# A change to a kernel

A Trainium2 kernel in raw Bass. Each change is traced through the code before it is run; then its result is given, and at the end why.

## The inputs

From the reference program:

~~~python
kernel_name = 'mk_gnn_ffn_d1_gnn_r16_ef57d3'
~~~

The reference program's inputs, by name, type and shape:

~~~text
x: float32 [3125, 256]
src: int32 [53125]
dst: int32 [53125]
edge_type_8: int32 [53125]
L0_gnn_weight: float32 [8, 256, 256]
L0_gnn_bias: float32 [256]
L0_ffn_gate_w: float32 [256, 16]
L0_ffn_gate_b: float32 [16]
L0_ffn_w1: float32 [16, 256, 512]
L0_ffn_w2: float32 [16, 256, 512]
L0_ffn_w3: float32 [16, 512, 256]
~~~

## The kernel

This version passes the check below. Parts that the changes do not touch are left out, as marked.

~~~python
from contextlib import ExitStack
import concourse.bass as bass
from concourse import mybir
F32 = mybir.dt.float32
F32R = mybir.dt.float32r
F16 = mybir.dt.float16
I32 = mybir.dt.int32
ALU = mybir.AluOpType
ACT = mybir.ActivationFunctionType
AX = mybir.AxisListType
P = 128
NODES, DIM, RELS = 3125, 256, 8
EDGES = 53125
EXPERTS, HIDDEN = 16, 512
EPS = 1e-5
KT = DIM // P
HT = HIDDEN // P
TP = 125
TILES = NODES // TP
XN = 6
LOAD = 5
X_LOADS = TILES // LOAD
SPREAD = ((0, 112), (112, TP))
CE = 125
CHUNKS = EDGES // CE
TC = CHUNKS // TILES
GROUPS = ((0, 3), (3, 6), (6, 9), (9, 12), (12, 15), (15, 17))
NG = len(GROUPS)
HALF = NG // 2
GC = 3
EQ, EJ = 85, CHUNKS // 85
HOT = NG
HOT_AHEAD = 3
WIN = 32
KEYS = WIN * RELS
SPAN = 280
MAX_OFF = SPAN - WIN
TK = TP * RELS
BK = SPAN * RELS
GEN_W = 5
GEN_N = TP // GEN_W
SCALE = 2.0 ** 11
LOWEST = -3.0e38
NEVER = -30000.0
RO = RELS * DIM
QW = 512
PAIRS = 2 * NODES
SLOT_TILES = (PAIRS + EXPERTS * P) // P
SLOTS = SLOT_TILES * P
AHEAD = 3
OCT = 8
HALF_OCT = OCT // 2
OCTS = -(-(SLOT_TILES + AHEAD) // OCT)
XS_TILES = OCTS * OCT
ZT = 7
W12 = 2 * KT * HIDDEN
W3 = HT * DIM
YR = 2 * (W12 + W3) // DIM
LAST_PAIRS = 2
FIRST_PART = 21
HOT_TILES = 18
MID_TOKEN = TILES // 2 * TP
E_STEP = 32
# ... lines 64 to 66 left out
def build(nc, x, src, dst, etype, w_rel, b_rel, gate_w, gate_b, w1, w2, w3, out):
    x_tab = nc.dram_tensor("x_tab", (NODES, 2 * DIM), F16, kind="Internal").ap()
    x2_tab = nc.dram_tensor("x2_tab", (NODES, DIM), F32, kind="Internal").ap()
    xs_tab = nc.dram_tensor("xs_tab", (XS_TILES * P, DIM), F32, kind="Internal").ap()
    y_tab = nc.dram_tensor("y_tab", (SLOTS, DIM), F32, kind="Internal").ap()
    with ExitStack() as ctx:
        def sb(name, shape, dt=F32):
            return ctx.enter_context(nc.sbuf_tensor(name, shape, dt))
        def sem(name):
            return ctx.enter_context(nc.semaphore(name))
        ident = sb("ident", [P, P])
        ones = sb("ones", [P, P])
        before = sb("before", [P, P], F16)
# ... lines 80 to 119 left out
        TG = [1, TILES, NG]
# ... lines 121 to 140 left out
        TE = [TP, TILES, EXPERTS]
        ET = [TP, EXPERTS, TILES]
# ... lines 143 to 156 left out
        EE = [TP, EXPERTS, EXPERTS]
# ... lines 158 to 177 left out
        t_rank = sb("t_rank", [1, EXPERTS])
# ... lines 179 to 190 left out
        xsT = operands[:, 0:2 * DIM].rearrange("p (h k n) -> p h k n", h=2, k=KT)
        hidT = operands[:, 2 * DIM:2 * DIM + 2 * HIDDEN].rearrange("p (h k n) -> p h k n", h=2, k=HT)
        hot_room = hot[0:TP, :, :, :].rearrange("p g c k -> p (g c k)")
        got_room = got[0:TP, :, :].rearrange("p c d -> p (c d)")
        got_hots = 2 * (TILES - HOT_TILES) * P
        slot_hot = got_room[:, got_hots:got_hots + 2 * TILES * SLOT_TILES].rearrange("p (n h) -> p n h", h=SLOT_TILES)
        token = sb("token", [P, XS_TILES], I32)
        first_idx = sb("first_idx", [P, 2], I32)
        oct_idx = sb("oct_idx", [P, OCT], I32)
        oct_f = sb("oct_f", [1, EXPERTS])
        oct_r = sb("oct_r", [1, EXPERTS], I32)
        oct_end = sb("oct_end", [1, EXPERTS], I32)
        xg = x_sb[:, 0:OCT, :]
        low_hi = sb("low_hi", [TP, 2, TILES])
# ... lines 205 to 209 left out
        half_f = sb("half_f", [1, 1])
        pairs_i = sb("pairs_i", [1, 1], I32)
        early_i = sb("early_i", [1, 1], I32)
# ... lines 213 to 218 left out
        xs = ffn[:, 2 * HIDDEN + DIM:2 * HIDDEN + 3 * DIM].rearrange("p (s d) -> p s d", s=2)
        ps = ctx.enter_context(nc.psum_tensor("ps", [P, 8, QW], F32))
# ... lines 221 to 291 left out
        token_done = sem("token_done")
        oct_ready = sem("oct_ready")
        oct_got = [sem(f"oct_got{n}") for n in range(2)]
        xs_stored = sem("xs_stored")
        raw_in = [sem(f"raw_in{k}") for k in range(2)]
        first_high = sem("first_high")
        silu_loaded = sem("silu_loaded")
        split_high = sem("split_high")
        split12 = sem("split12")
        split3 = sem("split3")
        slot_free = sem("slot_free")
        xs_first = [sem(f"xs_first{n}") for n in range(2)]
        xs_in = [sem(f"xs_in{n}") for n in range(2)]
        xs_turned = sem("xs_turned")
        xsT_high = sem("xsT_high")
        xsT_ready = sem("xsT_ready")
        up1_done = sem("up1_done")
        up2_done = sem("up2_done")
# ... lines 310 to 323 left out
        WIN_BANK, MSG_BANK, T_BANK, GATE_BANK = (0, 1, 2, 5, 6, 7), 3, 4, 4
        UP_BANK, XS_BANK, HID_BANK, Y_BANK = 0, 2, 3, 4
        SUM_BANK = (5, 6, 7, 0, 1, 2)
        CHOICE_STEPS = 6
        SWEEP_STEPS = 2 * CHOICE_STEPS + 7
        RANK_BANK, LATE_BANK, CODE_BANK, INV_BANK = 0, 2, 6, 5
        tab_stores = -(-SLOT_TILES // ZT)
        def bc(ap, shape, axis):
            return ap.unsqueeze(axis).to_broadcast(shape)
        def buffer(i, n0, n1):
            return sums[:, bass.ds(i % 2, 1), :, :, n0:n1].rearrange("p a k r n -> p (a k r) n")
        def low_hot(k, t):
            n = (t if t < HOT_TILES else t - HOT_TILES) * 2 + k
            return (hot_room if t < HOT_TILES else got_room)[:, n * P:(n + 1) * P]
        rank_at = ps[0:TP, RANK_BANK, 0:FIRST_PART * EXPERTS].rearrange("p (t e) -> p t e", e=EXPERTS)
        late_at = ps[0:TP, LATE_BANK, 0:(TILES + 1 - FIRST_PART) * EXPERTS].rearrange("p (t e) -> p t e", e=EXPERTS)
        def node_tile(i, b, single):
            return nc.s_assert_within(i * single + b, 0, TILES - 1,
                                      skip_runtime_bounds_check_because="single is zero in general sweeps, b in a single one")
        @block.sync
        def _(sp):
            for n in range(X_LOADS):
                if n == 2:
                    for hbm, rows in ((dst, e_dst), (etype, e_typ), (src, e_src)):
                        sp.dma_start(rows, hbm.rearrange("(q e) -> q e", q=EQ)).then_inc(edges_in, 16)
                t0, t1 = n * LOAD, (n + 1) * LOAD
                rows = x[t0 * TP:t1 * TP, :].rearrange("(t p) d -> p t d", p=TP)
                for p0, p1 in SPREAD:
                    sp.dma_start(acc[p0:p1, t0:t1, :], rows[p0:p1, :, :]).then_inc(batch_moved[n], 16)
            sp.dma_start(bias[:, :], b_rel.rearrange("(a d) -> a d", a=1).to_broadcast([P, DIM])).then_inc(small_in, 16)
            sp.dma_start(gw_sb[:, :, :], gate_w.rearrange("(k p) e -> p k e", p=P)).then_inc(small_in, 16)
            sp.dma_start(gb_sb[:, :], gate_b.rearrange("(a d) -> a d", a=1).to_broadcast([P, EXPERTS])).then_inc(small_in, 16)
            sp.dma_start(w_raw, w_rel.rearrange("r (a p) i -> p (r a) i", p=P)).then_inc(w_in, 16)
            for n in range(X_LOADS):
# ... lines 358 to 360 left out
                for p0, p1 in SPREAD:
                    sp.dma_start(rows[p0:p1, :, :], got[p0:p1, c0:c0 + LOAD, :]).then_inc(batch_moved[n], 16)
            sp.wait_ge(zeros_set, 1)
            for n in range(tab_stores):
# ... lines 365 to 368 left out
            def load_expert(i, k, e):
                for hbm, at, n in ((w1, 0, KT), (w2, W12 // 2, KT), (w3, W12, HT)):
                    cols = W3 if hbm is w3 else W12 // 2
                    place = raw[:, k, at:at + cols].rearrange("p (k n) -> p k n", k=n)
                    sp.dma_start(place, hbm[bass.ds(e, 1), :, :].rearrange("a (k p) n -> p (a k) n", p=P)).then_inc(raw_in[k], 16)
            sp.wait_ge(counts_ready, 5)
            visits = sp.value_load(n_visits[0:1, 0:1], min_val=TILES, max_val=TILES * TILES * GEN_W)
            most = TILES * TILES * GEN_W
            before = sp.snap(visits // most * (most - TILES), min_val=0, max_val=most - TILES)
            for n in range(X_LOADS):
# ... lines 379 to 382 left out
                for p0, p1 in SPREAD:
                    sp.dma_start(rows[p0:p1, :, :], x_sb[p0:p1, t0:t1, :]).then_inc(x2_stored, 16)
            sp.wait_ge(tail_clear, visits + 1)
            sp.sem_inc(tiles_begun, 1)
# ... lines 387 to 390 left out
            def store_oct(q):
                for n in range(2):
                    sp.wait_ge(oct_got[n], (q + 1) * HALF_OCT * 16)
                    sp.sem_inc(tiles_begun, 1)
                    sp.dma_start(xs_tab[bass.ds((q * 2 + n) * HALF_OCT * P, HALF_OCT * P), :].rearrange("(t p) d -> p t d", p=P),
                                 xg[:, n * HALF_OCT:(n + 1) * HALF_OCT, :]).then_inc(xs_stored, 16)
                    sp.wait_ge(xs_stored, (q * 2 + n + 2) * 16)
                    sp.sem_inc(tiles_begun, 1)
            sp.sem_inc(xs_stored, 16)
# ... lines 400 to 419 left out
        def _(pool):
            nc.gpsimd.memset(ident[:, :], 0.0).then_inc(pool_const, 1)
            nc.gpsimd.memset(ones[:, :], 1.0).then_inc(pool_const, 1)
            nc.gpsimd.memset(ones_h[:, :], 1.0).then_inc(pool_const, 1)
            pool.wait_ge(pool_const, 3)
            nc.gpsimd.affine_select(out=ident[:, :], in_=ident[:, :], compare_op=ALU.not_equal, fill=1.0, base=0,
                                    pattern=[[-1, P]], channel_multiplier=1).then_inc(const_ready, 1)
            nc.gpsimd.affine_select(out=before[:, :], in_=ones_h[:, :], compare_op=ALU.is_gt, fill=0.0, base=0,
                                    pattern=[[1, P]], channel_multiplier=-1).then_inc(const_ready, 1)
            nc.gpsimd.iota(iota_i[:, :], pattern=[[1, KEYS]], base=0, channel_multiplier=0).then_inc(iota_ready, 1)
            nc.gpsimd.iota(tile_i[:, :, :], pattern=[[1, TILES], [0, NG]], base=0, channel_multiplier=0).then_inc(iota_ready, 1)
            nc.gpsimd.iota(token_i[:, 0:2 * TILES], pattern=[[0, 2], [1, TILES]], base=-(TILES // 2), channel_multiplier=0).then_inc(iota_ready, 1)
            nc.gpsimd.iota(token_i[:, 2 * TILES:], pattern=[[0, 1]], base=0, channel_multiplier=1).then_inc(iota_ready, 1)
            nc.gpsimd.memset(ffn[:, :], 0.0).then_inc(zeros_set, 1)
            nc.gpsimd.memset(logit[:, :, :], 0.0).then_inc(acc_init, 1)
            def gather_turn(n):
                for g, (c0, c1) in enumerate(GROUPS):
                    pool.wait_ge(idx_ready, n * NG + g + 1)
                    pool.sem_inc(gathers_begun, 1)
                    for c in range(c0, c1):
                        nc.gpsimd.indirect_dma_start(
                            got[:, c, :], None, x_tab,
                            bass.IndirectOffsetOnAxis(ap=idx[:, c:c + 1], axis=0)).then_inc(gathered[c], 16)
            for n in range(X_LOADS):
                pool.wait_ge(batch_moved[n], 4 * 16)
# ... lines 445 to 449 left out
            def split_expert(i, k, used):
                e = i * 2 + k
                pool.wait_ge(raw_in[k], (i + 1) * 48)
                for n, (at, cols, free, from_one, done) in enumerate(((0, W12, up2_done, 0, split12), (W12, W3, y_done, 1, split3))):
# ... lines 454 to 458 left out
                    high = part[:, 2 * k, at:at + cols]
                    nc.gpsimd.tensor_scalar(high, whole, 1.0, 0.0, ALU.mult, ALU.add).then_inc(split_high, 1)
                    pool.wait_ge(split_high, (e - 2) * 2 + n + 1)
                    nc.gpsimd.tensor_tensor(part[:, 2 * k + 1, at:at + cols], whole, high.bitcast(F32),
                                            ALU.subtract).then_inc(done, 1)
            def gather_oct(q):
                pool.wait_ge(xs_stored, (q * 2 + 1) * 16)
                pool.sem_inc(slot_free, 1)
                nc.gpsimd.tensor_copy(oct_idx[:, :], token[:, bass.ds(q * OCT, OCT)]).then_inc(oct_ready, 1)
                pool.wait_ge(oct_ready, q + 1)
                pool.sem_inc(slot_free, 1)
                for u in range(OCT):
                    nc.gpsimd.indirect_dma_start(
                        xg[:, u, :], None, x2_tab,
                        bass.IndirectOffsetOnAxis(ap=oct_idx[:, u:u + 1], axis=0)).then_inc(oct_got[u // HALF_OCT], 16)
            pool.wait_ge(token_done, 2)
            pool.wait_ge(tabs_zeroed, tab_stores * 16)
            pool.wait_ge(x2_stored, 2 * X_LOADS * 16)
            for u in range(2):
                nc.gpsimd.indirect_dma_start(
                    xs[:, u, :], None, x2_tab,
                    bass.IndirectOffsetOnAxis(ap=first_idx[:, u:u + 1], axis=0)).then_inc(xs_first[u], 16)
            gather_oct(0)
            pool.wait_ge(owner_done, 4)
            with pool.Fori(1, EXPERTS // 2) as i:
                for k in range(2):
                    begin = pool.value_load(oct_end[0:1, bass.ds(i * 2 + k - 1, 1)], min_val=1, max_val=OCTS)
# ... lines 486 to 492 left out
            last_oct = pool.value_load(oct_end[0:1, EXPERTS - 1:EXPERTS], min_val=1, max_val=OCTS)
            pool.wait_ge(xs_stored, (last_oct * 2 + 1) * 16)
            pool.sem_inc(slot_free, 1)
            def wait_stored(k, t):
                stored = pool.value_load(need[0:1, k, t:t + 1], min_val=16, max_val=(SLOT_TILES + 1) * 16)
                pool.wait_ge(y_stored, stored)
                pool.sem_inc(slot_free, 1)
            for t in range(TILES):
                if t % LOAD == 0:
                    wait_stored(0, t + LOAD - 1)
                nc.gpsimd.indirect_dma_start(
                    y1[:, t, :], None, y_tab,
                    bass.IndirectOffsetOnAxis(ap=pos2[:, 0, t:t + 1], axis=0)).then_inc(y_got[t], 16)
            pool.wait_ge(split12, EXPERTS)
            pool.wait_ge(split3, EXPERTS)
            for t in range(TILES):
# ... lines 509 to 515 left out
                nc.gpsimd.indirect_dma_start(
                    y2[:, t % YR, :], None, y_tab,
                    bass.IndirectOffsetOnAxis(ap=pos2[:, 1, t:t + 1], axis=0)).then_inc(y_got[t], 16)
        @block.scalar
        def _(act):
            for free in (moved_on, tail_clear, x2_kept):
                act.sem_inc(free, 1)
            act.sem_inc(y_stored, 16)
            act.wait_ge(zero_set, 1)
            def spread_x(n):
                t0, t1 = n * LOAD, (n + 1) * LOAD
                act.wait_ge(stats_done, t1)
                nc.scalar.activation(dev[0:TP, t0:t1], mv[0:TP, t0:t1, 1], ACT.Sqrt, bias=eps[0:TP, 1:2], scale=SCALE ** -2).then_inc(dev_done, 1)
            spread_x(0)
            for t in range(TILES):
# ... lines 531 to 546 left out
            def clear_sums(v):
                act.wait_ge(tile_summed, v + 1)
                act.sem_inc(tiles_begun, 1)
                nc.scalar.copy(room[:, 0:KT * BK], zero[:, 0:1].to_broadcast([P, KT * BK])).then_inc(sums_clear, 1)
            def clear_tail(i):
                nc.scalar.copy(buffer(i, SPAN - TP, SPAN), zero[:, 0:1].unsqueeze(1).to_broadcast([P, KT * RELS, TP])).then_inc(tail_clear, 1)
            def spread(v):
                act.wait_ge(stats2_done, v + 1)
                nc.scalar.activation(dev2[0:TP, :], mv2[0:TP, 1:2], ACT.Sqrt, bias=eps[0:TP, 0:1]).then_inc(dev2_done, 1)
            def keep_x2(v, i, b):
                tile = node_tile(i, b, single)
                act.wait_ge(xn2_ready, v + 1)
                nc.scalar.copy(x_sb[0:TP, bass.ds(tile, 1), :].rearrange("p a d -> p (a d)"), xn2[0:TP, :]).then_inc(x2_kept, 1)
                act.wait_ge(x2_turned, v + 2)
                act.wait_ge(gate_done, v + 1)
                nc.scalar.copy(x2T[:, :, :], ps[:, T_BANK, 0:KT * TP].rearrange("p (k n) -> p k n", k=KT)).then_inc(x2T_ready, 1)
            def move_on(v, i, groups):
                act.wait_ge(win_added, groups + NG)
                act.sem_inc(tiles_begun, 1)
                act.wait_ge(tile_summed, v + 1)
                act.sem_inc(tiles_begun, 1)
                nc.scalar.copy(buffer(i + 1, 0, SPAN - TP), buffer(i, TP, SPAN)).then_inc(moved_on, 1)
            def clear_old(v, i):
                act.wait_ge(moved_on, v + 2)
                clear_tail(i)
# ... lines 572 to 604 left out
            def first_weights(k):
                act.wait_ge(raw_in[k], 48)
                nc.scalar.copy(part[:, 2 * k, :], raw[:, k, :]).then_inc(first_high, 1)
            first_weights(0)
            nc.scalar.activation(dev2[0:TP, :], mv2[0:TP, 1:2], ACT.Silu).then_inc(silu_loaded, 1)
            def load_xs(j, s):
                act.wait_ge(xs_stored, (j // HALF_OCT + 2) * 16)
                act.dma_start(xs[:, s, :], xs_tab[bass.ds(j * P, P), :]).then_inc(xs_in[s], 16)
            def high_xs(j, s):
                act.wait_ge(xs_turned, j + 1)
                nc.scalar.copy(xsT[:, 0, :, :], ps[:, XS_BANK, 0:DIM].rearrange("p (k n) -> p k n", k=KT)).then_inc(xsT_high, 1)
                load_xs(j + 2, s)
            def high_hid(j):
                act.wait_ge(hid_turned, j + 1)
                nc.scalar.copy(hidT[:, 0, :, :], ps[:, HID_BANK, :].rearrange("p (k n) -> p k n", k=HT)).then_inc(hidT_high, 1)
            def expert_tile(i, u, first=False):
                j = i * 2 + u
                if not first:
                    act.wait_ge(y_done, j)
                    high_hid(j - 1)
                act.wait_ge(up1_done, j + 1)
                act.wait_ge(hid_ready, j)
                nc.scalar.activation(gate, ps[:, UP_BANK, :], ACT.Silu).then_inc(gate_ready, 1)
                act.wait_ge(up2_done, j + 1)
                high_xs(j + 1, 1 - u)
                if not first:
                    store_y(j - 1)
            def store_y(j):
                act.wait_ge(y_ready, j + 2)
                act.dma_start(y_tab[bass.ds(j * P, P), :], y_sb).then_inc(y_stored, 16)
            act.wait_ge(owner_done, 3)
            act.sem_inc(tiles_begun, 1)
            final_j = act.value_load(final[0:1, 0:1], min_val=0, max_val=SLOT_TILES - 1)
            pairs = act.value_load(pairs_i[0:1, 0:1], min_val=EXPERTS // 2, max_val=SLOT_TILES // 2)
            high_xs(0, 0)
            first_weights(1)
            act.wait_ge(pos_done, 1)
            expert_tile(0, 0, first=True)
            expert_tile(0, 1)
            with act.Fori(1, pairs) as i:
                for u in range(2):
                    expert_tile(i, u)
            act.wait_ge(y_done, final_j + 1)
            high_hid(final_j)
            store_y(final_j)
            act.wait_ge(xs_in[0], (pairs + 1) * 16)
            act.wait_ge(xs_in[1], pairs * 16)
            act.sem_inc(tiles_begun, 1)
            banks = len(SUM_BANK)
            def keep_sum(t):
                act.wait_ge(part_done, t + 1)
                if t >= banks:
                    act.wait_ge(out_ready, t - banks + 1)
                nc.scalar.copy(ps[0:TP, SUM_BANK[t % banks], 0:DIM], acc[:, t, :]).then_inc(first_sum, 1)
# ... lines 659 to 661 left out
            for t in range(TILES):
# ... lines 663 to 665 left out
                act.dma_start(out[t * TP + p0:t * TP + p1, :], acc[p0:p1, t, :]).then_inc(out_stored, 16)
            act.wait_ge(y_stored, (pairs * 2 + 1) * 16)
            act.sem_inc(tiles_begun, 1)
        @block.vector
        def _(dve):
            steps = [0]
            def step(ins):
                steps[0] += 1
                ins.then_inc(vec_step, 1)
                dve.wait_ge(vec_step, steps[0])
# ... lines 676 to 695 left out
            def statistics(n):
                t0, t1 = n * LOAD, (n + 1) * LOAD
                dve.wait_ge(batch_moved[n], 2 * 16)
                for t in range(t0, t1):
                    v.bn_stats(stat[0:TP, t, :], acc[:, t, :]).then_inc(stats_raw, 1)
                for t in range(t0, t1):
                    dve.wait_ge(stats_raw, t + 1)
                    v.bn_aggr(mv[0:TP, t, :], stat[0:TP, t, :]).then_inc(stats_done, 1)
            def scales(n):
                t0, t1 = n * LOAD, (n + 1) * LOAD
                dve.wait_ge(dev_done, n + 1)
                v.reciprocal(rstd[0:TP, t0:t1], dev[0:TP, t0:t1]).then_inc(rstd_raw, 1)
                dve.wait_ge(rstd_raw, n + 1)
                v.scalar_tensor_tensor(out=shift_n[0:TP, t0:t1], in0=mv[0:TP, t0:t1, 0], scalar=-1.0, in1=rstd[0:TP, t0:t1],
                                       op0=ALU.mult, op1=ALU.mult).then_inc(rstd_done, 1)
            def low_row(t):
                dve.wait_ge(xn_ready, t + 1)
                dve.wait_ge(row_high, t + 1)
                row = got[0:TP, t % (3 * LOAD), :]
                v.tensor_tensor(row[:, DIM:], xn[0:TP, t % XN, :], row[:, 0:DIM], ALU.subtract).then_inc(row_low, 1)
            def edge_keys():
                dve.wait_ge(edges_in, 3 * 16)
                step(v.tensor_copy(dst_f, e_dst))
                v.scalar_tensor_tensor(out=key_f, in0=dst_f, scalar=float(RELS), in1=e_typ, op0=ALU.mult, op1=ALU.add)
                v.tensor_copy(src_f, e_src)
                by_chunk = dst_f.rearrange("p (j e) -> p j e", j=EJ)
                v.tensor_reduce(ends[:, 0, :], by_chunk, AX.X, ALU.min)
                v.tensor_reduce(ends[:, 1, :], by_chunk, AX.X, ALU.max).then_inc(edge_rows, 1)
            statistics(0)
            scales(0)
# ... lines 726 to 787 left out
            def one_hots(turn, g):
                for c in range(*GROUPS[g]):
                    v.tensor_scalar(hot[0:CE, g % HOT, c - GROUPS[g][0], :], key_row[0:CE, :], pass0[0:CE, 0:1],
                                    drel[0:CE, bass.ds(turn * TC + c, 1)], ALU.add, ALU.is_equal).then_inc(hot_ready, 1)
            def offsets(turn, half):
                return dve.value_load(packed_i[0:1, bass.ds(turn * 2 + half, 1)], min_val=0, max_val=2 ** 24 - 1)
            second_reg = dve.alloc_register("second_half")
            def add_window(v0, turn, g, w, i, offs):
                n = (v0 + turn) * NG + g
                c0, c1 = GROUPS[g]
                off = ((offs >> (8 * (g % HALF))) & 255) + w * GEN_N
                off = nc.s_assert_within(off, 0, MAX_OFF,
                                         skip_runtime_bounds_check_because="offs is zero in general sweeps, w in a single one")
                dve.wait_ge(group_done, n + 1)
                dve.wait_ge(win_added, n + NG)
                window = sums[:, bass.ds(i % 2, 1), :, :, bass.ds(off, WIN)].rearrange("p a k r n -> p (a k r) n")
                v.tensor_tensor(window, window, ps[:, WIN_BANK[g], :].rearrange("p (q n) -> p q n", n=WIN), ALU.add).then_inc(win_added, 1)
                v.tensor_copy(idx[0:CE, c0:c1], gidx[0:CE, bass.ds((turn + 1) * TC + c0, c1 - c0)]).then_inc(idx_ready, 1)
            def buffer_moved(visit_now):
                dve.wait_ge(moved_on, visit_now + 1)
                dve.wait_ge(tail_clear, visit_now + 1)
            def tile_at(table, tile):
                return table[0:TP, bass.ds(tile, 1), :].rearrange("p a d -> p (a d)")
            def add_tile(n, tile, bank=MSG_BANK):
                dve.wait_ge(tile_summed, n + 2)
                v.scalar_tensor_tensor(out=tile_at(acc, tile), in0=ps[0:TP, bank, 0:DIM], scalar=1.0 / SCALE, in1=tile_at(acc, tile),
                                       op0=ALU.mult, op1=ALU.add).then_inc(acc_added, 1)
                dve.wait_ge(acc_added, n + 2)
                dve.sem_inc(stats2_begun, 1)
                v.bn_stats(stat2[0:TP, :], tile_at(acc, tile)).then_inc(stats2_raw, 1)
                dve.wait_ge(stats2_raw, n + 1)
                dve.sem_inc(stats2_begun, 1)
                v.bn_aggr(mv2[0:TP, :], stat2[0:TP, :]).then_inc(stats2_done, 1)
            def normalize2(n, tile):
                dve.wait_ge(dev2_done, n + 1)
                v.reciprocal(rstd2[0:TP, :], dev2[0:TP, :]).then_inc(rstd2_done, 1)
                dve.wait_ge(rstd2_done, n + 1)
                dve.wait_ge(x2_kept, n + 1)
                dve.wait_ge(x2_turned, n + 1)
                v.tensor_scalar(xn2[0:TP, :], tile_at(acc, tile), mv2[0:TP, 0:1], rstd2[0:TP, 0:1],
                                ALU.subtract, ALU.mult).then_inc(xn2_ready, 1)
            def add_gate_bias(n, tile):
                dve.wait_ge(gate_done, n + 2)
                v.tensor_tensor(tile_at(logit, tile), ps[0:TP, GATE_BANK, 0:EXPERTS], gb_sb[0:TP, :], ALU.add).then_inc(logit_done, 1)
            def in_sweep(sweep):
                count = [0]
                def then(ins):
                    count[0] += 1
                    ins.then_inc(choice_step, 1)
                    dve.wait_ge(choice_step, sweep * SWEEP_STEPS + count[0])
                    dve.sem_inc(stats2_begun, 1)
                return then
# ... lines 840 to 866 left out
            def low_hots(t0, t1):
                for t in range(t0, t1):
                    for k in range(2):
                        last = v.tensor_scalar(low_hot(k, t), lane_row[0:TP, :], low_f[:, k, t:t + 1], value[:, t:t + 1],
                                               ALU.is_equal, ALU.mult)
                return last
            def add_bias(n):
                rows = acc[:, n * LOAD:(n + 1) * LOAD, :]
                v.scalar_tensor_tensor(out=rows, in0=bc(bias_ps, [TP, LOAD, DIM], 1), scalar=first_pass[0:TP, 0:1],
                                       in1=rows, op0=ALU.mult, op1=ALU.add).then_inc(bias_added, 1)
            def turn(v0, i, b, w, parts=True, norm=True, last=False, then=None):
                groups = [(i, g) for g in range(HALF, NG)] + ([] if last else [(i + 1, g) for g in range(HALF)])
                coming = groups[HOT_AHEAD:]
# ... lines 880 to 922 left out
            with dve.Fori(0, tiles_n) as b:
                with dve.Fori(0, wins_n) as w:
# ... lines 925 to 955 left out
                    v.memset(first_pass[:, :], 0.0)
                    v.tensor_scalar(pass0[:, :], pass0[:, :], float(GEN_N * RELS), None, ALU.add).then_inc(pass_ready, 1)
                    dve.wait_ge(pass_ready, b * GEN_W + w + 1)
            dve.wait_ge(logit_done, visits + 1)
# ... lines 960 to 985 left out
            step(v.tensor_reduce(code_at[:, :], e_code[:, :], AX.X, ALU.add))
            v.tensor_scalar(code_diag[:, :], ident[0:TP, 0:SLOT_TILES], code_at[:, 0:1], None, ALU.mult).then_inc(own_summed, 1)
            lanes(FIRST_PART, TILES, step)
            low_hots(16, 18)
            dve.wait_ge(code_spread, 1)
            step(v.tensor_copy(code_row[:, :], ps[0:TP, CODE_BANK, 0:SLOT_TILES]))
            PAIR = [TP, TILES, SLOT_TILES]
            for k in range(2):
                v.tensor_tensor(slot_hot[:, k * TILES:(k + 1) * TILES, :], bc(code[:, k, :], PAIR, 2),
                                bc(code_row[:, :], PAIR, 1), ALU.is_equal).then_inc(inv_hots, 1)
            low_hots(18, TILES).then_inc(inv_hots, 1)
            dve.wait_ge(x2_stored, 2 * X_LOADS * 16)
            dve.wait_ge(inv_summed, 1)
            v.tensor_scalar(first_idx[:, :], ps[:, INV_BANK, 0:2], float(MID_TOKEN), None, ALU.add).then_inc(token_done, 1)
            v.tensor_scalar(token[:, 0:SLOT_TILES], ps[:, INV_BANK, 0:SLOT_TILES], float(MID_TOKEN), None, ALU.add).then_inc(token_done, 1)
            dve.wait_ge(own_turned, 1)
            v.tensor_scalar(owner[:, 0:SLOT_TILES], ps[0:1, UP_BANK + 1, 0:SLOT_TILES], -1.0, None, ALU.add).then_inc(owner_done, 1)
            step(v.tensor_reduce(half_f[:, :], t_incl[0:1, :], AX.X, ALU.max))
            step(v.tensor_scalar(end_i[:, :], half_f[:, :], 1.0, None, ALU.add))
            step(v.tensor_scalar(pairs_i[:, :], end_i[:, :], 1, None, ALU.logical_shift_right))
            step(v.tensor_copy(half_f[:, :], pairs_i[:, :]))
            v.tensor_scalar(early_i[:, :], half_f[:, :], float(-LAST_PAIRS), None, ALU.add)
            v.memset(owner[:, SLOT_TILES:], 0).then_inc(owner_done, 1)
            v.tensor_scalar(final[:, :], half_f[:, :], 2.0, -1.0, ALU.mult, ALU.add).then_inc(owner_done, 1)
            def split_first(k, which):
                dve.wait_ge(first_high, k + 1)
                for at, cols, done in which:
                    v.tensor_tensor(part[:, 2 * k + 1, at:at + cols], raw[:, k, at:at + cols],
                                    part[:, 2 * k, at:at + cols].bitcast(F32), ALU.subtract).then_inc(done, 1)
            UP_PARTS, DOWN_PART = (0, W12, split12), (W12, W3, split3)
            split_first(0, (UP_PARTS,))
            dve.wait_ge(owner_done, 3)
            def positions():
                for hot_k in (hot1, hot2):
                    step(v.tensor_tensor(hot_k, hot_k, bc(t_off[:, :], TE, 1), ALU.mult))
                for k, hot_k in enumerate((hot1, hot2)):
                    step(v.tensor_reduce(pos_f[:, k, :], hot_k, AX.X, ALU.add))
                step(v.tensor_tensor(pos_f[:, :, :], pos_f[:, :, :], high_i[:, :, :], ALU.add))
                v.scalar_tensor_tensor(out=pos_f[:, :, :], in0=pos_f[:, :, :], scalar=float(P), in1=low_f[:, :, :],
                                       op0=ALU.mult, op1=ALU.add).then_inc(pos_done, 1)
                dve.wait_ge(pos_done, 1)
            SQUARE = [1, EXPERTS, EXPERTS]
            e_row = iota[0:1, 0:EXPERTS]
            def order_tables():
                dve.wait_ge(tail_clear, visits + 1)
                dve.sem_inc(stats2_begun, 1)
                step(v.tensor_reduce(rank[:, :], smaller[0:1, :, :], AX.X, ALU.add))
                step(v.tensor_tensor(same, bc(rank[:, :], SQUARE, 1), bc(e_row, SQUARE, 2), ALU.is_equal))
                step(v.tensor_tensor(below_1, same, bc(e_row, SQUARE, 1), ALU.mult))
                step(v.tensor_reduce(order_f[:, :], below_1, AX.X, ALU.add))
                v.tensor_copy(order[:, :], order_f[:, :]).then_inc(order_done, 1)
            def oct_tables():
                step(v.tensor_tensor(below_1, same, bc(t_incl[0:1, :], SQUARE, 1), ALU.mult))
                step(v.tensor_reduce(t_rank[:, :], below_1, AX.X, ALU.add))
                v.tensor_copy(t_end[:, :], t_rank[:, :])
                v.tensor_scalar(oct_f[:, EXPERTS - 1:], t_rank[:, EXPERTS - 1:EXPERTS], float(OCT + AHEAD), None, ALU.add)
                step(v.tensor_scalar(oct_f[:, 0:EXPERTS - 1], t_rank[:, 0:EXPERTS - 1], float(OCT - 1), None, ALU.add))
                step(v.tensor_copy(oct_r[:, :], oct_f[:, :]))
                step(v.tensor_scalar(oct_end[:, :], oct_r[:, :], OCT.bit_length() - 1, None, ALU.logical_shift_right))
                v.memset(oct_end[:, 0:2], 1).then_inc(owner_done, 1)
            def low_xs(j):
                dve.wait_ge(xsT_high, j + 1)
                v.tensor_tensor(xsT[:, 1, :, :], ps[:, XS_BANK, 0:DIM].rearrange("p (k n) -> p k n", k=KT),
                                xsT[:, 0, :, :].bitcast(F32), ALU.subtract).then_inc(xsT_ready, 1)
            def copy_y(j):
                dve.wait_ge(y_done, j + 2)
                dve.wait_ge(y_stored, (j + 1) * 16)
                v.tensor_copy(y_sb, ps[:, Y_BANK, 0:DIM]).then_inc(y_ready, 1)
            def low_hid(j):
                dve.wait_ge(hidT_high, j + 1)
                v.tensor_tensor(hidT[:, 1, :, :], ps[:, HID_BANK, :].rearrange("p (k n) -> p k n", k=HT),
                                hidT[:, 0, :, :].bitcast(F32), ALU.subtract).then_inc(hidT_ready, 1)
            def expert_tile(i, u, first=False):
                j = i * 2 + u
                if not first:
                    low_hid(j - 1)
                dve.wait_ge(gate_ready, j + 1)
                dve.wait_ge(up2_done, j + 1)
                dve.wait_ge(hid_turned, j)
                v.tensor_tensor(hid, gate, ps[:, UP_BANK + 1, :], ALU.mult).then_inc(hid_ready, 1)
                low_xs(j + 1)
                if not first:
                    copy_y(j - 1)
# ... lines 1069 to 1093 left out
            TILE_ROW = [1, TILES, EXPERTS]
# ... lines 1095 to 1105 left out
            def add_first(t):
                dve.wait_ge(y_got[t], 16)
                v.scalar_tensor_tensor(out=acc[:, t, :], in0=y1[0:TP, t, :], scalar=wts2[:, 0, t:t + 1],
                                       in1=acc[:, t, :], op0=ALU.mult, op1=ALU.add).then_inc(part_done, 1)
# ... lines 1110 to 1126 left out
        def _(pe):
# ... lines 1128 to 1130 left out
            PE_ONLY = bass.OrderedEngineSet([pe.engine])
# ... lines 1132 to 1141 left out
            def turn_weights(n):
                k, rp = n // 4, n % 4
                for a in range(4):
                    last = nc.tensor.transpose(ps[:, 5 + n % 3, a * P:(a + 1) * P], w_raw[:, rp * 4 + a, k * P:(k + 1) * P], ident[:, :])
                last.then_inc(w_turned, 1)
# ... lines 1147 to 1150 left out
            pe.wait_ge(first_ready, 1)
            mm(ps[:, 4, 0:CHUNKS + 1], ones[0:1, :], first_line, start=True, stop=True).then_inc(first_spread, 1)
            def window(v0, turn, g):
                c0, c1 = GROUPS[g]
                pe.wait_ge(win_added, (v0 + turn) * NG + g + 1)
                pe.wait_ge(hot_ready, (v0 + turn) * TC + c1)
                for c in range(c0, c1):
                    pe.wait_ge(gathered[c], (v0 + turn + 1) * 16)
                for k in range(KT):
                    for c in range(c0, c1):
                        for a in range(2):
                            last = mm(ps[:, WIN_BANK[g], k * KEYS:(k + 1) * KEYS], got[0:CE, c, a * DIM + k * P:a * DIM + (k + 1) * P],
                                      hot[0:CE, g % HOT, c - c0, :], start=(c == c0 and a == 0), stop=(c == c1 - 1 and a == 1))
                last.then_inc(group_done, 1)
            def messages(n, at, groups, bank=MSG_BANK):
                pe.wait_ge(win_added, groups + NG)
                pe.wait_ge(acc_added, n + 1)
                for k in range(KT):
                    for r in range(RELS):
                        last = mm(ps[:, bank, 0:DIM], sums[:, at, k, r, 0:P],
                                  wT[:, k, r * DIM:(r + 1) * DIM],
                                  start=(r == 0 and k == 0), stop=(r == RELS - 1 and k == KT - 1))
                last.then_inc(tile_summed, 1)
# ... lines 1174 to 1186 left out
            def turn_x2(n):
                pe.wait_ge(xn2_ready, n + 1)
                pe.wait_ge(logit_done, n + 1)
                for k in range(KT):
                    last = nc.tensor.transpose(ps[:, T_BANK, k * TP:(k + 1) * TP], xn2[0:TP, k * P:(k + 1) * P], ident[0:TP, 0:TP])
                last.then_inc(x2_turned, 1)
            def gate_logits(n):
                pe.wait_ge(x2T_ready, n + 1)
                for k in range(KT):
                    last = mm(ps[0:TP, GATE_BANK, 0:EXPERTS], x2T[:, k, :], gw_sb[:, k, :], start=(k == 0), stop=(k == KT - 1))
                last.then_inc(gate_done, 1)
# ... lines 1198 to 1202 left out
            with pe.Fori(0, tiles_n) as b:
                with pe.Fori(0, wins_n) as w:
# ... lines 1205 to 1207 left out
                    for g in range(HALF):
                        window(v0, 1, g)
                    def turn(i, at, norm=True):
                        window(v0, i, 3)
                        window(v0, i, 4)
                        window(v0, i, 5)
                        if norm:
                            turn_x2(v0 + i - 2)
                        window(v0, i + 1, 0)
                        if norm:
                            gate_logits(v0 + i - 2)
                        messages(v0 + i - 1, 1 - at, (v0 + i) * NG + HALF)
                        window(v0, i + 1, 1)
                        window(v0, i + 1, 2)
# ... lines 1222 to 1242 left out
            pe.wait_ge(own_summed, 1)
            mm(ps[0:TP, CODE_BANK, 0:SLOT_TILES], ones_h[0:TP, 0:TP], code_diag[:, :], start=True, stop=True).then_inc(code_spread, 1)
            nc.tensor.transpose(ps[0:1, UP_BANK + 1, 0:TP], own_at[:, 0:1], ident[0:TP, 0:TP]).then_inc(own_turned, 1)
            by_hots = ([(k, t) for k in range(2) for t in range(HOT_TILES)] + [(k, t) for k in range(2) for t in range(HOT_TILES, TILES)])
            for n, (k, t) in enumerate(by_hots):
# ... lines 1248 to 1250 left out
                    pe.wait_ge(inv_hots, 3)
                last = mm(ps[:, INV_BANK, 0:SLOT_TILES], low_hot(k, t), slot_hot[:, k * TILES + t, :],
                          start=(n == 0), stop=(n == 2 * TILES - 1))
            last.then_inc(inv_summed, 1)
            pe.wait_ge(upto_kept, 2)
            pe.wait_ge(owner_done, 3)
            def turn_xs(i, u, first=False):
                if first:
                    pe.wait_ge(xs_first[u], 16)
                else:
                    pe.wait_ge(xs_in[u], i * 16)
                for k in range(KT):
                    last = nc.tensor.transpose(ps[:, XS_BANK, k * P:(k + 1) * P], xs[:, u, k * P:(k + 1) * P], ident[:, :])
                last.then_inc(xs_turned, 1)
            PARTS = ((0, 0), (0, 1), (1, 0))
            def place(e):
                return pe.snap(e % 2 * 2, min_val=0, max_val=2)
            def down(j, e):
                at = place(e)
                pe.wait_ge(split3, e + 1)
                pe.wait_ge(y_ready, j + 1)
                pe.wait_ge(hidT_ready, j + 1)
                for k in range(HT):
                    for a, b in PARTS:
                        last = mm(ps[:, Y_BANK, 0:DIM], hidT[:, a, k, :],
                                  part3[:, bass.ds(at + b, 1), k, :].rearrange("p a n -> p (a n)"),
                                  start=(k == 0 and a + b == 0), stop=(k == HT - 1 and a == 1))
                last.then_inc(y_done, 1)
# ... lines 1279 to 1282 left out
            def owner_at(register, j):
                pe.reg_load(loaded, owner[0:1, bass.ds(j, 1)])
                pe.reg_alu(register, loaded, 0, ALU.max)
            def up(j, at, w, done):
                for k in range(KT):
                    for a, b in PARTS:
                        last = mm(ps[:, UP_BANK + w, :], xsT[:, a, k, :],
                                  part12[:, bass.ds(at + b, 1), w, k, :].rearrange("p a n -> p (a n)"),
                                  start=(k == 0 and a + b == 0), stop=(k == KT - 1 and a == 1))
                last.then_inc(done, 1)
            def turn_hid(j):
                pe.wait_ge(hid_ready, j + 1)
                for k in range(HT):
                    last = nc.tensor.transpose(ps[:, HID_BANK, k * P:(k + 1) * P], hid[:, k * P:(k + 1) * P], ident[:, :])
                last.then_inc(hid_turned, 1)
            def expert_tile(i, u, first=False):
                j = i * 2 + u
                if not first:
                    turn_hid(j - 1)
                e = pe.snap(this, min_val=0, max_val=EXPERTS - 1)
                at = place(e)
                pe.wait_ge(split12, e + 1)
                pe.wait_ge(gate_ready, j)
                pe.wait_ge(xsT_ready, j + 1)
                up(j, at, 0, up1_done)
                up(j, at, 1, up2_done)
                owner_at(coming, j + 1)
                turn_xs(i + u, 1 - u, first=first)
                if not first:
                    down(j - 1, pe.snap(prev, min_val=0, max_val=EXPERTS - 1))
                pe.reg_mov(prev, this)
                pe.reg_mov(this, coming)
            final_j = pe.value_load(final[0:1, 0:1], min_val=0, max_val=SLOT_TILES - 1)
            pairs = pe.value_load(pairs_i[0:1, 0:1], min_val=EXPERTS // 2, max_val=SLOT_TILES // 2)
            owner_at(this, 0)
            turn_xs(0, 0, first=True)
            expert_tile(0, 0, first=True)
            expert_tile(0, 1)
            with pe.Fori(1, pairs) as i:
                for u in range(2):
                    expert_tile(i, u)
            turn_hid(final_j)
            down(final_j, pe.snap(prev, min_val=0, max_val=EXPERTS - 1))
_INS = ["x", "src", "dst", "edge_type_8", "L0_gnn_weight", "L0_gnn_bias", "L0_ffn_gate_w", "L0_ffn_gate_b",
        "L0_ffn_w1", "L0_ffn_w2", "L0_ffn_w3"]
def kernel(**inputs):
# ... lines 1329 to 1333 left out
    for name in _INS:
        a = np.ascontiguousarray(inputs[name])
        arrays[f"in_{name}"] = a
        args.append(nc.dram_tensor(f"in_{name}", a.shape, mybir.dt.from_np(a.dtype), kind="ExternalInput").ap())
    out = nc.dram_tensor("out", (NODES, DIM), F32, kind="ExternalOutput").ap()
# ... lines 1339 to 1341 left out
~~~

## The check

Each version is built for the chip and then run in the instruction-level simulator with its race detector on. The run must end, and the outputs must be finite and agree with the reference within bounds. A version can fail by a data race, a semaphore race, a deadlock, NaN or inf, wrong values, a read of memory that it has not written, or a refusal by the build. The simulator fills memory that was never written with NaN and refuses most reads of bytes that still belong to an earlier tile. The race detector takes semaphore waits and drains, with what follows from them, as order. Queue order serves between TensorE's matmuls and transposes, except in the row-tile case below; on another engine it does not order a compute instruction's write after an earlier compute instruction's read, whatever the distance. It also counts as data races, when nothing orders them, two engines on one PSUM bank and 32-partition quadrant, reads included; two matmuls from different row tiles of one tiling mode into one bank and quadrant; and two Pool instructions in which different Q7 cores both read or both write the same 16 partitions, the cores being counted from each operand's start partition. A wait on an engine's compute instruction covers its earlier compute instructions. Most reads of SBUF or PSUM bytes last written under another tensor's name are refused, padding included.

## Change 1, to the kernel above

~~~diff
--- before.py
+++ after.py
@@ -47,10 +47,10 @@
 PAIRS = 2 * NODES
 SLOT_TILES = (PAIRS + EXPERTS * P) // P
 SLOTS = SLOT_TILES * P
-AHEAD = 3
+DIRECT = 4
 OCT = 8
 HALF_OCT = OCT // 2
-OCTS = -(-(SLOT_TILES + AHEAD) // OCT)
+OCTS = -(-(SLOT_TILES + 2 - DIRECT) // OCT)
 XS_TILES = OCTS * OCT
 ZT = 7
 W12 = 2 * KT * HIDDEN
@@ -194,8 +194,9 @@
         got_room = got[0:TP, :, :].rearrange("p c d -> p (c d)")
         got_hots = 2 * (TILES - HOT_TILES) * P
         slot_hot = got_room[:, got_hots:got_hots + 2 * TILES * SLOT_TILES].rearrange("p (n h) -> p n h", h=SLOT_TILES)
-        token = sb("token", [P, XS_TILES], I32)
-        first_idx = sb("first_idx", [P, 2], I32)
+        token = sb("token", [P, XS_TILES + DIRECT], I32)
+        first_idx = sb("first_idx", [P, DIRECT], I32)
+        xs_ahead = sb("xs_ahead", [P, DIRECT - 2, DIM])
         oct_idx = sb("oct_idx", [P, OCT], I32)
         oct_f = sb("oct_f", [1, EXPERTS])
         oct_r = sb("oct_r", [1, EXPERTS], I32)
@@ -300,7 +301,7 @@
         split12 = sem("split12")
         split3 = sem("split3")
         slot_free = sem("slot_free")
-        xs_first = [sem(f"xs_first{n}") for n in range(2)]
+        xs_first = [sem(f"xs_first{n}") for n in range(DIRECT)]
         xs_in = [sem(f"xs_in{n}") for n in range(2)]
         xs_turned = sem("xs_turned")
         xsT_high = sem("xsT_high")
@@ -464,7 +465,7 @@
             def gather_oct(q):
                 pool.wait_ge(xs_stored, (q * 2 + 1) * 16)
                 pool.sem_inc(slot_free, 1)
-                nc.gpsimd.tensor_copy(oct_idx[:, :], token[:, bass.ds(q * OCT, OCT)]).then_inc(oct_ready, 1)
+                nc.gpsimd.tensor_copy(oct_idx[:, :], token[:, bass.ds(q * OCT + DIRECT, OCT)]).then_inc(oct_ready, 1)
                 pool.wait_ge(oct_ready, q + 1)
                 pool.sem_inc(slot_free, 1)
                 for u in range(OCT):
@@ -474,9 +475,9 @@
             pool.wait_ge(token_done, 2)
             pool.wait_ge(tabs_zeroed, tab_stores * 16)
             pool.wait_ge(x2_stored, 2 * X_LOADS * 16)
-            for u in range(2):
+            for u in range(DIRECT):
                 nc.gpsimd.indirect_dma_start(
-                    xs[:, u, :], None, x2_tab,
+                    xs[:, u, :] if u < 2 else xs_ahead[:, u - 2, :], None, x2_tab,
                     bass.IndirectOffsetOnAxis(ap=first_idx[:, u:u + 1], axis=0)).then_inc(xs_first[u], 16)
             gather_oct(0)
             pool.wait_ge(owner_done, 4)
@@ -608,12 +609,13 @@
             first_weights(0)
             nc.scalar.activation(dev2[0:TP, :], mv2[0:TP, 1:2], ACT.Silu).then_inc(silu_loaded, 1)
             def load_xs(j, s):
-                act.wait_ge(xs_stored, (j // HALF_OCT + 2) * 16)
-                act.dma_start(xs[:, s, :], xs_tab[bass.ds(j * P, P), :]).then_inc(xs_in[s], 16)
-            def high_xs(j, s):
+                act.wait_ge(xs_stored, ((j - DIRECT) // HALF_OCT + 2) * 16)
+                act.dma_start(xs[:, s, :], xs_tab[bass.ds((j - DIRECT) * P, P), :]).then_inc(xs_in[s], 16)
+            def high_xs(j, s, load=True):
                 act.wait_ge(xs_turned, j + 1)
                 nc.scalar.copy(xsT[:, 0, :, :], ps[:, XS_BANK, 0:DIM].rearrange("p (k n) -> p k n", k=KT)).then_inc(xsT_high, 1)
-                load_xs(j + 2, s)
+                if load:
+                    load_xs(j + 2, s)
             def high_hid(j):
                 act.wait_ge(hid_turned, j + 1)
                 nc.scalar.copy(hidT[:, 0, :, :], ps[:, HID_BANK, :].rearrange("p (k n) -> p k n", k=HT)).then_inc(hidT_high, 1)
@@ -626,7 +628,7 @@
                 act.wait_ge(hid_ready, j)
                 nc.scalar.activation(gate, ps[:, UP_BANK, :], ACT.Silu).then_inc(gate_ready, 1)
                 act.wait_ge(up2_done, j + 1)
-                high_xs(j + 1, 1 - u)
+                high_xs(j + 1, 1 - u, load=not first)
                 if not first:
                     store_y(j - 1)
             def store_y(j):
@@ -636,7 +638,7 @@
             act.sem_inc(tiles_begun, 1)
             final_j = act.value_load(final[0:1, 0:1], min_val=0, max_val=SLOT_TILES - 1)
             pairs = act.value_load(pairs_i[0:1, 0:1], min_val=EXPERTS // 2, max_val=SLOT_TILES // 2)
-            high_xs(0, 0)
+            high_xs(0, 0, load=False)
             first_weights(1)
             act.wait_ge(pos_done, 1)
             expert_tile(0, 0, first=True)
@@ -647,8 +649,8 @@
             act.wait_ge(y_done, final_j + 1)
             high_hid(final_j)
             store_y(final_j)
-            act.wait_ge(xs_in[0], (pairs + 1) * 16)
-            act.wait_ge(xs_in[1], pairs * 16)
+            act.wait_ge(xs_in[0], pairs * 16)
+            act.wait_ge(xs_in[1], (pairs - 1) * 16)
             act.sem_inc(tiles_begun, 1)
             banks = len(SUM_BANK)
             def keep_sum(t):
@@ -996,7 +998,7 @@
             low_hots(18, TILES).then_inc(inv_hots, 1)
             dve.wait_ge(x2_stored, 2 * X_LOADS * 16)
             dve.wait_ge(inv_summed, 1)
-            v.tensor_scalar(first_idx[:, :], ps[:, INV_BANK, 0:2], float(MID_TOKEN), None, ALU.add).then_inc(token_done, 1)
+            v.tensor_scalar(first_idx[:, :], ps[:, INV_BANK, 0:DIRECT], float(MID_TOKEN), None, ALU.add).then_inc(token_done, 1)
             v.tensor_scalar(token[:, 0:SLOT_TILES], ps[:, INV_BANK, 0:SLOT_TILES], float(MID_TOKEN), None, ALU.add).then_inc(token_done, 1)
             dve.wait_ge(own_turned, 1)
             v.tensor_scalar(owner[:, 0:SLOT_TILES], ps[0:1, UP_BANK + 1, 0:SLOT_TILES], -1.0, None, ALU.add).then_inc(owner_done, 1)
@@ -1038,8 +1040,8 @@
                 step(v.tensor_tensor(below_1, same, bc(t_incl[0:1, :], SQUARE, 1), ALU.mult))
                 step(v.tensor_reduce(t_rank[:, :], below_1, AX.X, ALU.add))
                 v.tensor_copy(t_end[:, :], t_rank[:, :])
-                v.tensor_scalar(oct_f[:, EXPERTS - 1:], t_rank[:, EXPERTS - 1:EXPERTS], float(OCT + AHEAD), None, ALU.add)
-                step(v.tensor_scalar(oct_f[:, 0:EXPERTS - 1], t_rank[:, 0:EXPERTS - 1], float(OCT - 1), None, ALU.add))
+                v.tensor_scalar(oct_f[:, EXPERTS - 1:], half_f[:, :], 2.0, float(OCT + 1 - DIRECT), ALU.mult, ALU.add)
+                step(v.tensor_scalar(oct_f[:, 0:EXPERTS - 1], t_rank[:, 0:EXPERTS - 1], float(OCT - 1 - DIRECT), float(OCT), ALU.add, ALU.max))
                 step(v.tensor_copy(oct_r[:, :], oct_f[:, :]))
                 step(v.tensor_scalar(oct_end[:, :], oct_r[:, :], OCT.bit_length() - 1, None, ALU.logical_shift_right))
                 v.memset(oct_end[:, 0:2], 1).then_inc(owner_done, 1)
@@ -1254,13 +1256,14 @@
             last.then_inc(inv_summed, 1)
             pe.wait_ge(upto_kept, 2)
             pe.wait_ge(owner_done, 3)
-            def turn_xs(i, u, first=False):
-                if first:
-                    pe.wait_ge(xs_first[u], 16)
+            def turn_xs(i, u, direct=False):
+                if direct:
+                    pe.wait_ge(xs_first[2 * i + u], 16)
                 else:
-                    pe.wait_ge(xs_in[u], i * 16)
+                    pe.wait_ge(xs_in[u], (i - 1) * 16)
+                rows = xs_ahead if direct and i else xs
                 for k in range(KT):
-                    last = nc.tensor.transpose(ps[:, XS_BANK, k * P:(k + 1) * P], xs[:, u, k * P:(k + 1) * P], ident[:, :])
+                    last = nc.tensor.transpose(ps[:, XS_BANK, k * P:(k + 1) * P], rows[:, u, k * P:(k + 1) * P], ident[:, :])
                 last.then_inc(xs_turned, 1)
             PARTS = ((0, 0), (0, 1), (1, 0))
             def place(e):
@@ -1295,7 +1298,7 @@
                 for k in range(HT):
                     last = nc.tensor.transpose(ps[:, HID_BANK, k * P:(k + 1) * P], hid[:, k * P:(k + 1) * P], ident[:, :])
                 last.then_inc(hid_turned, 1)
-            def expert_tile(i, u, first=False):
+            def expert_tile(i, u, first=False, direct=False):
                 j = i * 2 + u
                 if not first:
                     turn_hid(j - 1)
@@ -1307,7 +1310,7 @@
                 up(j, at, 0, up1_done)
                 up(j, at, 1, up2_done)
                 owner_at(coming, j + 1)
-                turn_xs(i + u, 1 - u, first=first)
+                turn_xs(i + u, 1 - u, direct=direct)
                 if not first:
                     down(j - 1, pe.snap(prev, min_val=0, max_val=EXPERTS - 1))
                 pe.reg_mov(prev, this)
@@ -1315,10 +1318,12 @@
             final_j = pe.value_load(final[0:1, 0:1], min_val=0, max_val=SLOT_TILES - 1)
             pairs = pe.value_load(pairs_i[0:1, 0:1], min_val=EXPERTS // 2, max_val=SLOT_TILES // 2)
             owner_at(this, 0)
-            turn_xs(0, 0, first=True)
-            expert_tile(0, 0, first=True)
-            expert_tile(0, 1)
-            with pe.Fori(1, pairs) as i:
+            turn_xs(0, 0, direct=True)
+            expert_tile(0, 0, first=True, direct=True)
+            expert_tile(0, 1, direct=True)
+            expert_tile(1, 0, direct=True)
+            expert_tile(1, 1)
+            with pe.Fori(2, pairs) as i:
                 for u in range(2):
                     expert_tile(i, u)
             turn_hid(final_j)
~~~

### Trace

1. The hunks in order.
   - Constants: `AHEAD` goes and `DIRECT = 4` comes; `OCTS` and `XS_TILES` change.
   - SBUF: `token` becomes `XS_TILES + DIRECT` columns, `first_idx` four columns, and `xs_ahead` [128, 2, 256] fp32 is new.
   - Semaphores: `xs_first` has four entries.
   - Pool: `gather_oct` reads `token` from `q * OCT + DIRECT`; four direct gathers go out instead of two.
   - ACT: `load_xs` subtracts `DIRECT` in its wait and its row; the first two `high_xs` calls load nothing; the final `xs_in` waits each drop by 16.
   - DVE: `first_idx` takes four columns of `INV_BANK`; both formulas for `oct_f` change.
   - PE: `turn_xs` has a direct form, the waits use `i - 1`, two more tiles are peeled, and the loop starts at 2.

2. Constants. `PAIRS` is 6250, so `SLOT_TILES` = (6250 + 2048) // 128 = 64. The old `OCTS` is ceil(67/8) = 9. The new one is ceil(62/8) = 8, so `XS_TILES` = 64 and `token` has 68 columns. Oct q now holds slot tiles 8q+4 to 8q+11. The last oct, q = 7, reads `token` columns 60 to 67, inside the tensor. The printed write covers `token[:, 0:SLOT_TILES]`, columns 0 to 63. The writer of the tail is in a left-out line; the old kernel needed a tail too (64 to 71), and nothing printed decides this.

3. Are the four direct tiles written before they are read? `first_idx` reads `ps[:, INV_BANK, 0:DIRECT]` after `inv_summed`, and Pool waits `token_done` ≥ 2. Gathers 0 and 1 go to `xs`, 2 and 3 to `xs_ahead[:, u - 2, :]`, each with its own semaphore. PE waits `xs_first[2 * i + u]`: `turn_xs(0,0)` takes 0, `expert_tile(0,0)` calls `turn_xs(0,1)` and takes 1, `expert_tile(0,1)` calls `turn_xs(1,0)` and takes 2 from `xs_ahead[:, 0]`, and `expert_tile(1,0)` calls `turn_xs(1,1)` and takes 3 from `xs_ahead[:, 1]`. Every read has a wait for the full 16, which is the count at which the Trainium skill's DMA page says the data has landed.

4. Do the loads overwrite a slot still in use? `expert_tile(0,1)` on ACT runs `high_xs(2, 0)`, which waits `xs_turned` ≥ 3 and then loads slot 4 into `xs[:, 0]`. The last reader of that half was tile 0, counted by `xs_turned` 1. Next `high_xs(3, 1)` loads slot 5 after count 4. At `high_xs(4, 0)` the wait is 5, after PE turned slot 4, and slot 6 is loaded. The reuse is ordered by `act.wait_ge(xs_turned, j + 1)`.

5. Do the `xs_in` counts agree? `expert_tile(1,1)` calls `turn_xs(2, 0)`: `xs_in[0]` ≥ 16, the load of slot 4. The loop trip i = 2, u = 0 calls `turn_xs(2, 1)`: `xs_in[1]` ≥ 16, slot 5. The last trip, i = pairs − 1 and u = 1, calls `turn_xs(pairs, 0)`: (pairs − 1)·16, slot 2·pairs. ACT's loads run from `high_xs(2)` to `high_xs(2*pairs)`, that is slots 4 to 2·pairs + 2. The even ones number pairs and the odd ones pairs − 1, matching the final waits `pairs * 16` and `(pairs - 1) * 16`. Each semaphore has one load in flight, since the next waits for PE's turn of the last.

6. Addresses. The row is (j − 4)·128. The largest j is 2·32 + 2 = 66, row tile 62, below 64. The smallest in the loop is 5 − 4 = 1. In bounds.

7. Does Pool gather every oct that ACT waits for? The last load is j = 2·pairs + 2, xs_tab tile 2·pairs − 2, so 2·pairs − 1 tiles must be stored, or (2·pairs + 6) >> 3 octs. The new line gives `half_f[:, :], 2.0, float(OCT + 1 - DIRECT)`, then a shift by `OCT.bit_length() - 1` = 3. `half_f` was last set by `step(v.tensor_copy(half_f[:, :], pairs_i[:, :]))`, so it holds pairs. The result is (2·pairs + 5) >> 3, the octs for 2·pairs − 2 tiles. It is one tile short.

8. Cross-check of that count against the old kernel. There the last load was also slot 2·pairs + 2, so 2·pairs + 3 tiles were needed. The old value was (T + 11) >> 3 with T tiles in use; T is 2·pairs or 2·pairs − 1, and the worse case gives (2·pairs + 10) >> 3 = ceil((2·pairs + 3)/8), exact. Less four direct tiles, 2·pairs − 1 is right, and the new formula really lost one.

9. When does the shortfall change the oct? Only when 2·pairs − 2 is a multiple of 8, so pairs = 25 or 29 in the reachable range 25 to 32 (for T at least 49).
   - pairs = 28: needed 62 >> 3 = 7, given 61 >> 3 = 7. Fine.
   - pairs = 29: needed 64 >> 3 = 8, given 63 >> 3 = 7.
   In the second case ACT's last load is j = 60, tile 56, with wait (56 // 4 + 2)·16 = 256. The initial 16 and fourteen half-octs give 240. ACT never passes, `store_y` does not follow, and Pool later stands at `wait_stored`. That is a hang.

10. How likely is pairs = 29? T is the sum over 16 experts of the rounded-up counts of 128 rows. 6250/128 = 48.8, plus about half a tile for each expert, gives near 56.8 with a spread near 1.2. T = 57 or 58 makes pairs 29; T = 55 or 56 makes 28. The first is about even odds. The router's counts are not on the page.

11. The other entries: `t_rank + 3`, at least 8, shifted, is ceil((t − 4)/8) and at least 1, covering slots to t − 1 as ceil(t/8) did before. `oct_end[:, 0:2]` = 1 now covers slots to 11 instead of 7. The largest value, (64 + 5) >> 3 = 8, equals `OCTS`. The two `oct_f` writes are disjoint, and the step on the second covers the first before `oct_r` is read. How the Pool loop uses begin and end is partly left out.

12. Space: `xs_ahead` adds 2 KiB per partition; the total cannot be formed.

13. Weighing. Buffers, waits and addresses close. The end of the last oct is one tile short, and with pairs = 29, the likeliest single value, ACT waits for 256 on `xs_stored` against 240. That hang depends on the routing only, not on the schedule. The forecast is a deadlock, with a real chance that the drawn counts give 28 or another harmless number.

Verdict before the run: it deadlocks (chance of passing: 43 in 100).

### Result

The version deadlocked.

~~~text
DeadlockException: Deadlock detected!
simulate(): machine quiescent with 6 timeline(s) still parked — deadlock:
  The program has branches, so an instruction said to be still to come may never run.
  Core 0: ACT is stuck at I-6177 (FusedRegOps, just before kernel.py:613): xs_stored (Sem195) is 240 and must be >= 256. Everything found on this core that adds to it has run; SP I-374 (DMACopy, kernel.py:396) is the last in program order.
  Core 0: SP is stuck at I-388 (DMACopy, kernel.py:418): out_ready (Sem250) is 0 and must be >= 1. DVE I-3946 (TensorScalarPtr, kernel.py:1126) would add 1, but comes 5 instructions after I-3936, where DVE is stuck; 24 more instructions would add to it.
  Core 0: PE is stuck at I-6410 (FusedRegOps, just before kernel.py:1278): hidT_ready (Sem219) is 57 and must be >= 58. DVE I-3936 (TensorTensor, kernel.py:1058) would add 1, but DVE is stuck at it.
  Core 0: PL is stuck at I-1267 (EventSemaphore, just before kernel.py:517): y_stored (Sem222) is 912 and must be >= 928. ACT I-1751 (DMACopy, kernel.py:636) adds 16 on each pass of its loop, and ACT is stuck in that loop at I-6177; 2 more instructions would add to it.
  Core 0: DVE is stuck at I-3936 (TensorTensor, kernel.py:1058): hidT_high (Sem218) is 57 and must be >= 58. ACT I-1723 (TensorCopy, kernel.py:621) adds 1 on each pass of its loop, and ACT is stuck in that loop at I-6177; 2 more instructions would add to it.
~~~

## Trying a fix

Steps 7 to 9 found this fault. ACT stands at kernel.py:613 with `xs_stored` 240 against 256, the pairs = 29 case; PE, DVE and Pool wait behind it. `float(OCT + 1 - DIRECT)` must supply one more, giving (2·pairs + 6) >> 3 octs.

~~~diff
--- before.py
+++ after.py
@@ -1041,5 +1041,5 @@
                 step(v.tensor_reduce(t_rank[:, :], below_1, AX.X, ALU.add))
                 v.tensor_copy(t_end[:, :], t_rank[:, :])
-                v.tensor_scalar(oct_f[:, EXPERTS - 1:], half_f[:, :], 2.0, float(OCT + 1 - DIRECT), ALU.mult, ALU.add)
+                v.tensor_scalar(oct_f[:, EXPERTS - 1:], half_f[:, :], 2.0, float(OCT + 2 - DIRECT), ALU.mult, ALU.add)
                 step(v.tensor_scalar(oct_f[:, 0:EXPERTS - 1], t_rank[:, 0:EXPERTS - 1], float(OCT - 1 - DIRECT), float(OCT), ALU.add, ALU.max))
                 step(v.tensor_copy(oct_r[:, :], oct_f[:, :]))
~~~

With pairs = 29 the last entry becomes 64 >> 3 = 8, so two more half-octs bring `xs_stored` to 272 and ACT's wait for 256 passes. With pairs = 32 it is 70 >> 3 = 8, still `OCTS`. The eighth oct reads `token` columns 60 to 67, whose tail is likely filled by a left-out line. No space is added. The remaining risk is a fault after tile 57 that the hang hid; most of the pipeline had already run. Chance of passing: 88 in 100.

The patched version ran through, but was refused by a rule of the check.

~~~text
negative_wait: it waits on a semaphore against a negative constant, or a register that may be negative, for which a chip waits for ever: leave such a wait out: ['Activation_tmp_1801']
~~~

### A second try, on top of the first

The first try's fault is gone: the run went through, and a fault under a rule of the check that the deadlock hid now shows. The message names one register, `Activation_tmp_1801`, and no line. Change 1 gives ACT two register waits that hold a subtraction: `((j - DIRECT) // HALF_OCT + 2) * 16`, whose dividend is 2i − 1 at u = 0, and `(pairs - 1) * 16`. Neither is negative in the run; likely one of them has a range that the rule cannot bound at zero. PE's `(i - 1) * 16` has the same form. The repair tried here keeps every wait yet forms its count without subtracting. As `DIRECT` equals `HALF_OCT`, the first is (j // 4 + 1)·16. An initial 16 on each `xs_in`, as `y_stored` already has, turns the others into `i * 16`, `(pairs + 1) * 16` and `pairs * 16`.

~~~diff
--- before.py
+++ after.py
@@ -523,4 +523,6 @@
                 act.sem_inc(free, 1)
             act.sem_inc(y_stored, 16)
+            for n in range(2):
+                act.sem_inc(xs_in[n], 16)
             act.wait_ge(zero_set, 1)
             def spread_x(n):
@@ -610,5 +612,5 @@
             nc.scalar.activation(dev2[0:TP, :], mv2[0:TP, 1:2], ACT.Silu).then_inc(silu_loaded, 1)
             def load_xs(j, s):
-                act.wait_ge(xs_stored, ((j - DIRECT) // HALF_OCT + 2) * 16)
+                act.wait_ge(xs_stored, (j // HALF_OCT + (2 - DIRECT // HALF_OCT)) * 16)
                 act.dma_start(xs[:, s, :], xs_tab[bass.ds((j - DIRECT) * P, P), :]).then_inc(xs_in[s], 16)
             def high_xs(j, s, load=True):
@@ -650,6 +652,6 @@
             high_hid(final_j)
             store_y(final_j)
-            act.wait_ge(xs_in[0], pairs * 16)
-            act.wait_ge(xs_in[1], (pairs - 1) * 16)
+            act.wait_ge(xs_in[0], (pairs + 1) * 16)
+            act.wait_ge(xs_in[1], pairs * 16)
             act.sem_inc(tiles_begun, 1)
             banks = len(SUM_BANK)
@@ -1261,5 +1263,5 @@
                     pe.wait_ge(xs_first[2 * i + u], 16)
                 else:
-                    pe.wait_ge(xs_in[u], (i - 1) * 16)
+                    pe.wait_ge(xs_in[u], i * 16)
                 rows = xs_ahead if direct and i else xs
                 for k in range(KT):
~~~

Every printed wait of change 1 now has a sum or product of non-negative terms. The first loaded turn, `turn_xs(2, 0)`, waits for 32: the initial 16 and slot 4's load. ACT's initial increments precede its loads in program order, and each later load still follows PE's turn, so no uncounted increment races. ACT's load of slot 4 still waits for `xs_stored` 32, that of slot 60 for 256. The risk is that the named register belongs to some other wait. Chance of passing: 86 in 100.

The patched version passed the check.

The runs bear out the oct count at pairs = 29, and the last one shows that the rewritten waits satisfy the rule; the patched version was not run on a chip. The hunk of the first try cures the hang, and the four direct gathers stay. The second try only quiets the check: its rewritten waits ask for the same loads and stores as before, and none of the old counts was negative in the run. The hunks of the second try were not tested apart, so which wait the rule meant stays open. That a left-out line fills the `token` tail was the first try's guess. The loads of slots 2·pairs + 1 and 2·pairs + 2 still have no reader and could be dropped.

## Why change 1 failed

The rule is the code's own semaphore arithmetic: every half-oct that ACT waits for must be gathered by Pool and stored by SP, whether or not PE reads the loaded tile. Before the change `OCT + AHEAD` protected the last one. A chip would hang too, with the same counts.

The second rule is in the check's own message: a chip waits for ever on a negative count, so a register that may be negative is refused, even where the run never makes it so. The printed counts of these ACT and PE waits subtracted nothing before the change. A semaphore that starts at 16 lets the number of completed loads be compared with `i * 16` in place of `(i - 1) * 16`.

The trace in hindsight. Steps 7 and 9 decided the hang, with the right cause. The recount holds: loads of slots 4 to 2·pairs + 2, 2·pairs − 1 tiles needed, and a shortfall that bites only at pairs 25 or 29 in the reachable range. The result settles the doubt of step 10: pairs was 29. That step's estimate of the routing, and "the likeliest single value" in step 13, were guesses, because the router's counts are not printed. Step 5 matched the `xs_in` counts and step 9 worked out the `xs_stored` wait, but neither asked whether the build can bound a subtracted register, which the check of the first try brought out. Steps 2 and 11 left the `token` tail and the use of `oct_end` in the Pool loop on left-out lines; no message names either, and the patched version passed with both as they were.

To carry over. When a prefetch is shifted by a few direct tiles, derive the last index that the consumer waits for and recompute the producer's rounded-up count from it, at the sizes where the rounding steps. Loads that nobody reads still wait. Form the shifted wait counts without a subtraction that the build may be unable to bound at zero.
